# A change to a kernel

A Trainium2 kernel in Tile for eight cores. Each change is traced through the code before it is run; then its result is given, and at the end why.

## The inputs

From the reference program:

~~~python
kernel_name = 'mk_prb_d1_jaxref_r4_11a978'
~~~

The reference program's inputs, by name, type and shape, before any split over the cores:

~~~text
L0_attn_x: bfloat16 [1, 4096, 256]
L0_attn_wq: bfloat16 [256, 256]
L0_attn_wk: bfloat16 [256, 256]
L0_attn_wv: bfloat16 [256, 256]
L0_attn_wgq: bfloat16 [256, 128]
L0_attn_wgk: bfloat16 [256, 128]
L0_attn_wgv: bfloat16 [256, 128]
L0_attn_r_out_w: bfloat16 [128, 256]
L0_attn_gate_local_w: bfloat16 [16, 16]
L0_attn_gate_remote_w: bfloat16 [16, 16]
L0_attn_w_out: bfloat16 [256, 256]
L0_ffn_Wr: bfloat16 [8, 256]
L0_ffn_W1: bfloat16 [8, 1024, 256]
L0_ffn_W2: bfloat16 [8, 256, 1024]
L0_ffn_W3: bfloat16 [8, 1024, 256]
~~~

## The kernel

This version passes the check below. Lines that stand in the diff are not repeated here, as marked.

~~~python
# ... lines 1 to 3 stand in the diff
from concourse import mybir
G = [list(range(8))]
BF = mybir.dt.bfloat16
F32 = mybir.dt.float32
F16 = mybir.dt.float16
AF = mybir.ActivationFunctionType
OP = mybir.AluOpType
AX = mybir.AxisListType
C = 112
NE = 7
def input_shard_spec():
    s = ("core_a", "core_b", "hbm")
# ... lines 16 to 22 stand in the diff
    p = np.arange(128)[:, None]
    f = np.arange(128)[None, :]
    ident = (p == f).astype(np.float32)
    tri = (p <= f).astype(np.float32)
    ones = np.ones((128, 128), np.float32)
    poolm = np.zeros((128, 2), np.float32)
    poolm[:64, 0] = 1 / 64
    poolm[64:, 1] = 1 / 64
    i = np.arange(64)[None, :]
    band = ((p > i) & (p <= i + 64)).astype(np.float32)
    band2 = np.concatenate([band, band], 1)
    cb = np.concatenate([ident, tri, ones, band2, poolm], 1).astype(bf)
    tab = np.zeros((8, 128, 128 + 512), np.float32)
    t = np.arange(512)[None, :]
    for r in range(8):
        b0 = band2.copy()
        if r == 0:
# ... lines 40 to 121 stand in the diff
            for j in range(4):
                T.transpose(t[:, j * 128:(j + 1) * 128], xb[:, j, k * 128:(k + 1) * 128], ident)
            A.copy(xT[:, k, :], t[:])
        wrT = sb.tile([128, 2, 8], BF, name="wrT")
# ... lines 126 to 132 stand in the diff
        for j in range(4):
            for k in range(2):
                T.matmul(lg[:, j * 8:(j + 1) * 8], xT[:, k, j * 128:(j + 1) * 128], wrT[:, k, :], start=(k == 0), stop=(k == 1))
        swr = sb.tile([128, 8], F32, name="swr")
        V.tensor_copy(swr[:], lg[:, 32:40])
        l = sb.tile([128, 4, 8], F32, name="l")
# ... lines 139 to 145 stand in the diff
        oh = sb.tile([128, 4, 7], BF, name="oh")
        rev = cft[:, 9:37].rearrange("p (j e) -> p j e", j=4)
        V.tensor_reduce(mx[:], l[:, :, 1:8], AX.X, OP.max)
        V.tensor_tensor(w_[:], l[:, :, 1:8], mx[:].unsqueeze(2).to_broadcast([128, 4, 7]), OP.is_equal)
# ... lines 150 to 170 stand in the diff
        g0 = sb.tile([128, 4], F32, name="g0")
        ge = sb.tile([128, 4], F32, name="ge")
        ma = sb.tile([128, 4], F32, name="ma")
# ... lines 174 to 233 stand in the diff
            for eo in range(2):
                A.activation(Qeo[:, hh, :, eo, :], t[:].rearrange("p (n q) -> p n q", n=8), AF.Identity, scale=cft[:, eo:eo + 1])
            for lo, hi in ((0, 320), (320, 576)):
                t = ps((128, hi - lo))
# ... lines 238 to 324 stand in the diff
                T.matmul(sc[r][64 * eo:64 * eo + 64, :], GKT[32 * r:32 * r + 32, :], GQ[32 * r:32 * r + 32, eo, :], start=True, stop=True)
        pls = []
        for r in range(4):
            pe = sb.tile([128, 512], BF, name=f"pel{r}")
# ... lines 329 to 334 stand in the diff
            t = ps((128, 272))
            for jj in range(2):
                j = jp * 2 + jj
                for r in range(4):
                    T.matmul(t[:, jj * 136 + r * 34:jj * 136 + (r + 1) * 34], pls[r][:, j * 128:(j + 1) * 128],
                             GVx[:, r, :, :].rearrange("p e d -> p (e d)"), start=True, stop=True)
            tv = t[:].rearrange("p (j h d) -> p j h d", j=2, d=17)
            ls = rlsum[:, 2 * jp:2 * jp + 2, :]
            V.tensor_copy(ls, tv[:, :, :, 16])
            rl = wk.tile([128, 2, 8], F32, name="rl2")
            V.reciprocal(rl[:], ls)
# ... lines 346 to 402 stand in the diff
                T.matmul(a[:], wall[0][:, f, k * 128:(k + 1) * 128], own[:, k, :], start=(k == 0), stop=(k == 1))
            for k in range(2):
                T.matmul(b[:], wall[0][:, f, 256 + k * 128:384 + k * 128], own[:, k, :], start=(k == 0), stop=(k == 1))
# ... lines 406 to 422 stand in the diff
                a, b = ps((128, 4 * C)), ps((128, 4 * C))
                for i in range(4):
                    f = q * 4 + i
# ... lines 426 to 445 stand in the diff
            for i in range(2):
                cc.wait_inc(cc.sems[i], 16, acquire=[fin[i]])
        ov = out[0].rearrange("(r j p) d -> p r j d", r=8, p=128)
        for i in range(2):
            for jj in range(2):
                eng = nc.sync if jj == 0 else nc.scalar
                eng.dma_start(out=ov[:, :, 2 * i + jj, :], in_=fin[i][:, :, jj * 256:(jj + 1) * 256])
~~~

## The check

Each version is built for the chip and then run in the instruction-level simulator with its race detector on. The run must end, and the outputs must be finite and agree with the reference within bounds. A version can fail by a data race, a semaphore race, a deadlock, NaN or inf, wrong values, a read of memory that it has not written, or a refusal by the build. The simulator fills memory that was never written with NaN and refuses most reads of bytes that still belong to an earlier tile. Tile gives a tile its slot at its first write; tiles of one tag take their slots in the order in which the code first writes them, while other ready work may be reordered; a deadlock over slots is found when the kernel is built.

## Change 1, to the kernel above

~~~diff
--- before.py
+++ after.py
@@ -1,3 +1,4 @@
+from contextlib import ExitStack
 import numpy as np
 import ml_dtypes
 import concourse.bass as bass
@@ -16,7 +17,7 @@
     return {
         "L0_ffn_W1": (None, s, None),
         "L0_ffn_W3": (None, s, None),
-        "L0_ffn_W2": (None, None, s),
+        "L0_ffn_W2": (None, s, None),
     }
 def _consts():
     bf = ml_dtypes.bfloat16
@@ -40,82 +41,132 @@
             b0[:64] = 0
         tab[r, :, :128] = b0
         tab[r, :, 128:] = (p % 64) <= (r * 8 + t // 64)
-    ch = np.concatenate([np.broadcast_to(np.arange(C * NE)[None, :], (128, C * NE)), ident, ones], 1).astype(np.float16)
-    cf = np.zeros((128, 2 + NE + 28 + 1), np.float32)
+    cf = np.zeros((128, 46), np.float32)
     cf[:, 0] = 0.25 * ((np.arange(128) % 32) < 16)
     cf[:, 1] = 0.25 * ((np.arange(128) % 32) >= 16)
     cf[:, 2:2 + NE] = np.arange(128)[:, None] + C * np.arange(NE)[None, :]
     cf[:, 9:37] = np.tile(7 - np.arange(7), 4)[None, :]
     cf[:, 37] = -0.5
-    return cb, tab.astype(bf), ch, cf
+    cf[:, 38:46] = (np.arange(128)[:, None] // 16) == np.arange(8)[None, :]
+    return cb, tab.astype(bf), cf
 def kernel(tc, ins, outs):
     nc = tc.nc
     out = outs[0]
     V, A, P_, T = nc.vector, nc.scalar, nc.gpsimd, nc.tensor
     x = ins["L0_attn_x"][0]
-    cb, tab, ch, cf = _consts()
+    cb, tab, cf = _consts()
     cb_d = nc.inline_tensor(cb, name="cb_d")
     tab_d = nc.inline_tensor(tab, name="tab_d")
-    ch_d = nc.inline_tensor(ch, name="ch_d")
     cf_d = nc.inline_tensor(cf, name="cf_d")
     pid = nc.sync.partition_id()
     with tc.sbuf_pool(name="sb", bufs=1) as sb, tc.sbuf_pool(name="wk", bufs=2) as wk, \
             tc.psum_pool(name="ps", bufs=6) as pp, tc.psum_pool(name="pa", bufs=1) as pa:
         def ps(shape=(128, 512), dt=F32):
             return pp.tile(list(shape), dt, name="psb", tag="ps")
-        xb = sb.tile([128, 4, 256], BF, name="xb")
-        xh = sb.tile([64, 256], BF, name="xh")
-        nc.sync.dma_start(out=xb[:], in_=x[bass.ds(pid * 512, 512), :].rearrange("(j p) d -> p j d", p=128))
-        nc.sync.dma_start(out=xh[:], in_=x[bass.ds((pid * 512 + 4032) % 4096, 64), :])
         cbt = sb.tile([128, cb.shape[1]], BF, name="cbt")
         nc.scalar.dma_start(out=cbt[:], in_=cb_d[:, :])
         ident, tri, ones, band, poolm = cbt[:, 0:128], cbt[:, 128:256], cbt[:, 256:384], cbt[:, 384:512], cbt[:, 512:514]
         w13 = sb.tile([128, 2, 8, 256], BF, name="w13", tag="sA")
-        w1, w3 = w13[:, 0], w13[:, 1]
-        w2 = sb.tile([128, 8, 2, 128], BF, name="w2", tag="sB")
-        for s in (slice(0, 1), slice(1, 8)):
-            nc.sync.dma_start(out=w1[:, s], in_=ins["L0_ffn_W1"][s].rearrange("e f d -> f e d"))
-            nc.sync.dma_start(out=w3[:, s], in_=ins["L0_ffn_W3"][s].rearrange("e f d -> f e d"))
-            nc.sync.dma_start(out=w2[:, s], in_=ins["L0_ffn_W2"][s].rearrange("e (b p) f -> p e b f", p=128))
-        cft = sb.tile([128, cf.shape[1]], F32, name="cft")
-        nc.scalar.dma_start(out=cft[:], in_=cf_d[:, :])
-        wr = sb.tile([8, 256], BF, name="wr")
-        nc.scalar.dma_start(out=wr[:], in_=ins["L0_ffn_Wr"][:, :])
+        w2 = sb.tile([128, 2, 1024], BF, name="w2", tag="sB")
+        W1d, W3d = ins["L0_ffn_W1"], ins["L0_ffn_W3"]
+        W2d = ins["L0_ffn_W2"][:, :, :].rearrange("e d f -> (e d) f").rearrange("(g p) f -> p g f", p=128)
+        xb = sb.tile([128, 4, 256], BF, name="xb")
+        xh = sb.tile([64, 256], BF, name="xh")
         wts = {}
-        for nm in ("wq", "wk", "wv", "wgq", "wgk", "wgv", "w_out"):
+        def wload(eng, nm):
             d = ins["L0_attn_" + nm]
             t = sb.tile([128, 2, d.shape[1]], BF, name="t_" + nm)
-            nc.scalar.dma_start(out=t[:], in_=d[:, :].rearrange("(k p) n -> p k n", p=128))
+            eng.dma_start(out=t[:], in_=d[:, :].rearrange("(k p) n -> p k n", p=128))
             wts[nm] = t
-        rout = sb.tile([128, 256], BF, name="rout")
-        nc.gpsimd.dma_start(out=rout[:], in_=ins["L0_attn_r_out_w"][:, :])
-        gw = sb.tile([128, 2, 256], BF, name="gw")
-        for i, nm in enumerate(("gate_local_w", "gate_remote_w")):
-            nc.gpsimd.dma_start(out=gw[:, i, :], in_=ins["L0_attn_" + nm][:, :].rearrange("h d -> (h d)").unsqueeze(0).to_broadcast([128, 256]))
-        cht = sb.tile([128, ch.shape[1]], F16, name="cht")
-        nc.gpsimd.dma_start(out=cht[:], in_=ch_d[:, :])
-        io16, id16, on16 = cht[:, 0:C * NE], cht[:, C * NE:C * NE + 128], cht[:, C * NE + 128:C * NE + 256]
+        nc.scalar.dma_start(out=w13[:, 0, 0], in_=W1d[0])
+        nc.scalar.dma_start(out=w13[:, 1, 0], in_=W3d[0])
+        nc.sync.dma_start(out=xb[:], in_=x[bass.ds(pid * 512, 512), :].rearrange("(j p) d -> p j d", p=128))
+        nc.sync.dma_start(out=xh[:], in_=x[bass.ds((pid * 512 + 4032) % 4096, 64), :])
+        nc.sync.dma_start(out=w2[:, 0], in_=W2d[:, 0])
+        cft = sb.tile([128, cf.shape[1]], F32, name="cft")
+        nc.gpsimd.dma_start(out=cft[:], in_=cf_d[:, :])
+        wr = sb.tile([8, 256], BF, name="wr")
+        nc.gpsimd.dma_start(out=wr[:], in_=ins["L0_ffn_Wr"][:, :])
+        wload(nc.scalar, "wq")
+        wload(nc.scalar, "wk")
+        for s_ in (slice(1, 4), slice(4, 8)):
+            nc.sync.dma_start(out=w13[:, 0, s_], in_=W1d[s_].rearrange("e f d -> f e d"))
+            nc.sync.dma_start(out=w13[:, 1, s_], in_=W3d[s_].rearrange("e f d -> f e d"))
+            if s_.start == 1:
+                wload(nc.sync, "wv")
+                wload(nc.sync, "wgq")
+        nc.sync.dma_start(out=w2[:, 1], in_=W2d[:, 1])
+        gw = sb.tile([128, 2, 2], BF, name="gw")
+        with nc.allow_non_contiguous_dma(reason="tiny gate columns"):
+            for i, nm in enumerate(("gate_local_w", "gate_remote_w")):
+                nc.gpsimd.dma_start(out=gw[:, i, :], in_=ins["L0_attn_" + nm][:, :].rearrange("(k h) d -> (h d) k", k=2))
         tabt = sb.tile([128, 640], BF, name="tabt")
         nc.sync.dma_start(out=tabt[:], in_=tab_d[bass.ds(pid, 1), :, :].rearrange("o p f -> p (o f)"))
         lmask = tabt[:, 128:640]
+        for nm in ("wgk", "wgv", "w_out"):
+            wload(nc.sync, nm)
+        rout = sb.tile([128, 256], BF, name="rout")
+        nc.sync.dma_start(out=rout[:], in_=ins["L0_attn_r_out_w"][:, :])
         st = sb.tile([128, 5, 6], F32, name="st")
         mv = sb.tile([128, 5, 2], F32, name="mv")
         rs = sb.tile([128, 5], F32, name="rs")
         nh = sb.tile([128, 5], F32, name="nh")
         P_.memset(nh[:], -0.5)
-        P_.memset(mv[:], 0.0)
+        P_.memset(mv[:], 1.0)
+        P_.tensor_tensor(rs[:], mv[:, :, 1], nh[:], OP.pow)
+        mine = [sb.tile([128, 768], BF, name=f"mine{e}") for e in range(8)]
+        wall = [sb.tile([128, 8, 768], BF, name=f"wall{e}") for e in range(8)]
+        pl_mine = sb.tile([128, 2, 8], BF, name="pl_mine")
+        pl_all = sb.tile([128, 8, 16], BF, name="pl_all")
+        es = ExitStack()
+        cc = es.enter_context(tc.collective(replica_groups=G, shared_outs=[pl_all[:]] + [w[:] for w in wall], sems=9))
+        es.enter_context(tc.manual_schedule(engines={mybir.EngineType.PE, mybir.EngineType.Activation, mybir.EngineType.DVE}))
+        def w13T(e, evac):
+            t = ps((128, 512), BF)
+            for b in range(2):
+                T.transpose(t[:, b * 128:(b + 1) * 128], w13[:, 0, e, b * 128:(b + 1) * 128], ident)
+                T.transpose(t[:, 256 + b * 128:384 + b * 128], w13[:, 1, e, b * 128:(b + 1) * 128], ident)
+            evac(mine[e][:, 0:512], t[:])
+        def w2T(g, evac):
+            t = ps((128, 8, 4, 32), BF)
+            for f in range(8):
+                T.transpose(t[:, f].rearrange("p e d -> p (e d)"), w2[:, g, f * 128:(f + 1) * 128], ident)
+            for i in range(4):
+                evac(mine[g * 4 + i][:, 512:768].rearrange("p (f d) -> p f d", d=32), t[:, :, i, :])
+        def send(e):
+            cc.remote_dma_broadcast_einops(wall[e][:], mine[e][:], remote_sem=cc.sems[e], repeat="R p f -> S p R f")
+        def w2v(e, f):
+            return wall[e][:, :, 512 + f * 32:544 + f * 32]
+        w13T(0, A.copy)
+        V.bn_stats(st[:, 0, :], xb[:, 0, :])
+        V.bn_stats(st[:, 1, :], xb[:, 1, :])
+        w2T(0, A.copy)
+        send(0)
         for j in range(4):
-            V.bn_stats(st[:, j, :], xb[:, j, :])
+            if j >= 2:
+                V.bn_stats(st[:, j, :], xb[:, j, :])
             V.bn_aggr(mv[:, j, :], st[:, j, :])
         V.bn_stats(st[0:64, 4, :], xh[:])
         V.bn_aggr(mv[0:64, 4, :], st[0:64, 4, :])
-        P_.tensor_scalar(rs[:], mv[:, :, 1], 1e-5, None, OP.add)
+        V.tensor_scalar(rs[:], mv[:, :, 1], 1e-5, None, OP.add)
         P_.tensor_tensor(rs[:], rs[:], nh[:], OP.pow)
-        xn = sb.tile([128, 4, 256], BF, name="xn")
-        xnh = sb.tile([64, 256], BF, name="xnh")
-        for j in range(4):
-            V.tensor_scalar(xn[:, j, :], xb[:, j, :], mv[:, j, 0:1], rs[:, j:j + 1], OP.subtract, OP.mult)
-        V.tensor_scalar(xnh[:], xh[:], mv[0:64, 4, 0:1], rs[0:64, 4:5], OP.subtract, OP.mult)
+        io16 = sb.tile([128, C * NE], F16, name="io16")
+        P_.iota(io16[:], [[1, C * NE]], base=0, channel_multiplier=0, allow_small_or_imprecise_dtypes=True)
+        io16 = io16[:]
+        idon = sb.tile([128, 256], F16, name="idon")
+        P_.tensor_copy(idon[:, 0:128], ident)
+        P_.memset(idon[:, 128:256], 1.0)
+        id16, on16 = idon[:, 0:128], idon[:, 128:256]
+        Vx = sb.tile([128, 8, 16, 17], BF, name="Vx")
+        P_.memset(Vx[:, :, :, 16:17], 1.0)
+        mfull = sb.tile([128, 2, 4, 128], BF, name="mfull")
+        P_.tensor_copy(mfull[:, 0, 1:4, :], band.unsqueeze(1).to_broadcast([128, 3, 128]))
+        P_.tensor_copy(mfull[:, 1, :, :], band.unsqueeze(1).to_broadcast([128, 4, 128]))
+        P_.tensor_copy(mfull[:, 0, 0, :], tabt[:, 0:128])
+        GVx = sb.tile([128, 4, 2, 17], BF, name="GVx")
+        P_.memset(GVx[:], 0.0)
+        P_.memset(GVx[0:64, :, 0, 16:17], 1.0)
+        P_.memset(GVx[64:128, :, 1, 16:17], 1.0)
         xT = sb.tile([128, 2, 512], BF, name="xT")
         for k in range(2):
             t = ps(dt=BF)
@@ -126,7 +177,9 @@
         t = ps((128, 16), BF)
         for k in range(2):
             T.transpose(t[:, k * 8:(k + 1) * 8], wr[:, k * 128:(k + 1) * 128], ident[0:8, 0:8])
-        V.tensor_copy(wrT[:].rearrange("p k e -> p (k e)"), t[:])
+        A.copy(wrT[:].rearrange("p k e -> p (k e)"), t[:])
+        w13T(1, A.copy)
+        send(1)
         lg = ps((128, 64))
         for k in range(2):
             T.matmul(lg[:, 32:40], ones, wrT[:, k, :], start=(k == 0), stop=(k == 1))
@@ -139,7 +192,29 @@
         mb = mv[:, 0:4, 0:1].to_broadcast([128, 4, 8])
         V.tensor_tensor(l[:], mb, swr[:].unsqueeze(1).to_broadcast([128, 4, 8]), OP.mult)
         V.tensor_tensor(l[:], lg[:, 0:32].rearrange("p (j e) -> p j e", j=4), l[:], OP.subtract)
+        xn = sb.tile([128, 4, 256], BF, name="xn")
+        xnh = sb.tile([64, 256], BF, name="xnh")
+        for j in range(4):
+            V.tensor_scalar(xn[:, j, :], xb[:, j, :], mv[:, j, 0:1], rs[:, j:j + 1], OP.subtract, OP.mult)
+        V.tensor_scalar(xnh[:], xh[:], mv[0:64, 4, 0:1], rs[0:64, 4:5], OP.subtract, OP.mult)
         V.tensor_tensor(l[:], l[:], rs[:, 0:4].unsqueeze(2).to_broadcast([128, 4, 8]), OP.mult)
+        xnT = sb.tile([128, 2, 576], BF, name="xnT")
+        own = xnT[:, :, 64:576]
+        for k in range(2):
+            t = ps(dt=BF)
+            for j in range(4):
+                T.transpose(t[:, j * 128:(j + 1) * 128], xn[:, j, k * 128:(k + 1) * 128], ident)
+            V.tensor_copy(xnT[:, k, 64:576], t[:])
+        t = ps((128, 128), BF)
+        for k in range(2):
+            T.transpose(t[:, k * 64:(k + 1) * 64], xnh[:, k * 128:(k + 1) * 128], ident[0:64, 0:64])
+        A.copy(xnT[:, :, 0:64], t[:].rearrange("p (k t) -> p k t", k=2))
+        t = ps((128, 16))
+        for k in range(2):
+            for j in range(4):
+                T.matmul(t[:, k * 8 + 2 * j:k * 8 + 2 * j + 2], xn[:, j, k * 128:(k + 1) * 128], poolm, start=True, stop=True)
+        A.copy(pl_mine[:].rearrange("p k c -> p (k c)"), t[:])
+        cc.remote_dma_broadcast_einops(pl_all[:], pl_mine[:].rearrange("p k c -> p (k c)"), remote_sem=cc.sems[8], repeat="R p f -> S p R f")
         mx = sb.tile([128, 4], F32, name="mx")
         m2 = sb.tile([128, 4], F32, name="m2")
         w_ = sb.tile([128, 4, 7], F32, name="w_")
@@ -150,21 +225,10 @@
         V.tensor_tensor(w_[:], w_[:], rev, OP.mult)
         V.tensor_reduce(m2[:], w_[:], AX.X, OP.max)
         V.tensor_tensor(oh[:], rev, m2[:].unsqueeze(2).to_broadcast([128, 4, 7]), OP.is_equal)
-        pc = ps((128, 32))
-        T.matmul(pc[:, 0:28], tri, oh[:].rearrange("p j e -> p (j e)"), start=True, stop=False, skip_group_check=True)
-        for i in range(3):
-            n = 3 - i
-            T.matmul(pc[:, 7 * (i + 1):28].rearrange("p (j e) -> p j e", e=7), ones, oh[:, i:i + 1, :].to_broadcast([128, n, 7]),
-                     start=False, stop=(i == 2), skip_group_check=True)
         pos = sb.tile([128, 4], F32, name="pos")
         kb = sb.tile([128, 4], F32, name="kb")
         key = sb.tile([128, 4], F32, name="key")
-        V.tensor_tensor(w_[:], pc[:, 0:28].rearrange("p (j e) -> p j e", j=4), oh[:], OP.mult)
-        V.tensor_reduce(pos[:], w_[:], AX.X, OP.add)
         V.tensor_scalar(kb[:], m2[:], -float(C), float(7 * C - 1), OP.mult, OP.add)
-        V.tensor_scalar(key[:], pos[:], float(C), 1200.0, OP.is_gt, OP.mult)
-        V.tensor_tensor(key[:], key[:], pos[:], OP.add)
-        V.tensor_tensor(key[:], key[:], kb[:], OP.add)
         gx = sb.tile([128, 4, 8], F32, name="gx")
         pz = sb.tile([128, 4], F32, name="pz")
         pt = sb.tile([128, 4], F32, name="pt")
@@ -174,60 +238,9 @@
         V.tensor_tensor(ma[:], mx[:], l[:, :, 0], OP.max)
         P_.tensor_tensor(gx[:], l[:], ma[:].unsqueeze(2).to_broadcast([128, 4, 8]), OP.subtract)
         P_.tensor_tensor(pt[:], mx[:], ma[:], OP.subtract)
-        A.activation(gx[:], gx[:], AF.Exp)
-        A.activation(pt[:], pt[:], AF.Exp)
-        V.tensor_reduce(pz[:], gx[:], AX.X, OP.add)
-        V.reciprocal(pz[:], pz[:])
-        P_.tensor_tensor(g0[:], gx[:, :, 0], pz[:], OP.mult)
-        P_.tensor_tensor(ge[:], pt[:], pz[:], OP.mult)
-        P_.tensor_tensor(pz[:], g0[:], ge[:], OP.add)
-        P_.tensor_scalar(pz[:], pz[:], 1e-9, None, OP.max)
-        V.reciprocal(pz[:], pz[:])
-        P_.tensor_tensor(g0[:], g0[:], pz[:], OP.mult)
-        P_.tensor_tensor(ge[:], ge[:], pz[:], OP.mult)
-        mine = [sb.tile([128, 768], BF, name=f"mine{e}") for e in range(8)]
-        wall = [sb.tile([128, 8, 768], BF, name=f"wall{e}") for e in range(8)]
-        pl_mine = sb.tile([128, 2, 8], BF, name="pl_mine")
-        pl_all = sb.tile([128, 8, 16], BF, name="pl_all")
-        for e in range(8):
-            t = ps((128, 768), BF)
-            for b in range(2):
-                T.transpose(t[:, b * 128:(b + 1) * 128], w1[:, e, b * 128:(b + 1) * 128], ident)
-                T.transpose(t[:, 256 + b * 128:384 + b * 128], w3[:, e, b * 128:(b + 1) * 128], ident)
-                T.transpose(t[:, 512 + b * 128:640 + b * 128], w2[:, e, b, :], ident)
-            if e % 2 == 0:
-                V.tensor_copy(mine[e][:], t[:])
-            else:
-                A.copy(mine[e][:], t[:])
-        t = ps((128, 16))
-        for k in range(2):
-            for j in range(4):
-                T.matmul(t[:, k * 8 + 2 * j:k * 8 + 2 * j + 2], xn[:, j, k * 128:(k + 1) * 128], poolm, start=True, stop=True)
-        V.tensor_copy(pl_mine[:].rearrange("p k c -> p (k c)"), t[:])
-        with tc.collective(replica_groups=G, shared_outs=[pl_all[:]] + [w[:] for w in wall], sems=9) as cc:
-            def send(e):
-                cc.remote_dma_broadcast_einops(wall[e][:], mine[e][:], remote_sem=cc.sems[e], repeat="R p f -> S p R f")
-            send(0)
-            cc.remote_dma_broadcast_einops(pl_all[:], pl_mine[:].rearrange("p k c -> p (k c)"), remote_sem=cc.sems[8], repeat="R p f -> S p R f")
-            for e in range(1, 8):
-                send(e)
-            cc.wait_inc(cc.sems[8], 16, acquire=[pl_all[:]])
-            for e in range(8):
-                cc.wait_inc(cc.sems[e], 16, acquire=[wall[e][:]])
-        xnT = sb.tile([128, 2, 576], BF, name="xnT")
-        for k in range(2):
-            t = ps(dt=BF)
-            for j in range(4):
-                T.transpose(t[:, j * 128:(j + 1) * 128], xn[:, j, k * 128:(k + 1) * 128], ident)
-            V.tensor_copy(xnT[:, k, 64:576], t[:])
-        t = ps((128, 128), BF)
-        for k in range(2):
-            T.transpose(t[:, k * 64:(k + 1) * 64], xnh[:, k * 128:(k + 1) * 128], ident[0:64, 0:64])
-        V.tensor_copy(xnT[:, :, 0:64], t[:].rearrange("p (k t) -> p k t", k=2))
-        own = xnT[:, :, 64:576]
         Qeo = sb.tile([128, 2, 8, 2, 64], BF, name="Qeo")
         KT = sb.tile([128, 2, 576], BF, name="KT")
-        for hh in range(2):
+        def qk(hh):
             t = ps()
             for k in range(2):
                 T.matmul(t[:], wts["wq"][:, k, hh * 128:(hh + 1) * 128], own[:, k, :], start=(k == 0), stop=(k == 1))
@@ -238,87 +251,128 @@
                 for k in range(2):
                     T.matmul(t[:], wts["wk"][:, k, hh * 128:(hh + 1) * 128], xnT[:, k, lo:hi], start=(k == 0), stop=(k == 1))
                 V.tensor_copy(KT[:, hh, lo:hi], t[:])
-        Vx = sb.tile([128, 8, 16, 17], BF, name="Vx")
-        P_.memset(Vx[:, :, :, 16:17], 1.0)
-        for n2 in range(4):
+        def vproj(n2):
             t = ps()
             for i in range(2):
                 n = n2 * 2 + i
                 for k in range(2):
                     T.matmul(t[:, i * 256:(i + 1) * 256], xnT[:, k, 64 * n:64 * n + 128], wts["wv"][:, k, :], start=(k == 0), stop=(k == 1))
             V.tensor_copy(Vx[:, 2 * n2:2 * n2 + 2, :, 0:16], t[:].rearrange("p (n h d) -> p n h d", n=2, h=16))
-        GQ = sb.tile([128, 2, 512], BF, name="GQ")
-        t = ps()
-        for k in range(2):
-            T.matmul(t[:], wts["wgq"][:, k, :], own[:, k, :], start=(k == 0), stop=(k == 1))
-        for eo in range(2):
-            A.activation(GQ[:, eo, :], t[:], AF.Identity, scale=cft[:, eo:eo + 1])
-        Wg = sb.tile([128, 2, 32], BF, name="Wg")
-        gtmp = sb.tile([128, 2, 2, 256], F32, name="gtmp", tag="sC")
-        gred = sb.tile([128, 2, 32], F32, name="gred")
-        for i in range(2):
-            P_.tensor_tensor(gtmp[:, :, i, :], wts["wq"][:], gw[:, i, :].unsqueeze(1).to_broadcast([128, 2, 256]), OP.mult)
-        V.tensor_reduce(gred[:].rearrange("p k h -> p (k h)"), gtmp[:].rearrange("p k i (h d) -> p (k i h) d", d=16), AX.X, OP.add)
-        P_.tensor_copy(Wg[:], gred[:])
-        gts = sb.tile([128, 4, 32], F32, name="gts")
-        t = ps((128, 128))
-        for j in range(4):
-            for k in range(2):
-                T.matmul(t[:, j * 32:(j + 1) * 32], own[:, k, j * 128:(j + 1) * 128], Wg[:, k, :], start=(k == 0), stop=(k == 1))
-        A.activation(gts[:].rearrange("p j h -> p (j h)"), t[:], AF.Tanh, scale=0.5)
-        P_.tensor_scalar(gts[:], gts[:], 0.5, 0.5, OP.mult, OP.add)
-        mfull = sb.tile([128, 2, 4, 128], BF, name="mfull")
-        P_.tensor_copy(mfull[:, 0, 0, :], tabt[:, 0:128])
-        P_.tensor_copy(mfull[:, 0, 1:4, :], band.unsqueeze(1).to_broadcast([128, 3, 128]))
-        P_.tensor_copy(mfull[:, 1, :, :], band.unsqueeze(1).to_broadcast([128, 4, 128]))
+        def scores(bh, hh):
+            sc = [ps() for _ in range(4)]
+            for i in range(4):
+                n = bh * 4 + i
+                for r in range(4):
+                    T.matmul(sc[r][:, i * 128:(i + 1) * 128], KT[32 * r:32 * r + 32, hh, 64 * n:64 * n + 128],
+                             Qeo[32 * r:32 * r + 32, hh, n, :, :].rearrange("p e q -> p (e q)"), start=True, stop=True)
+            pes = []
+            for r in range(4):
+                pe = wk.tile([128, 4, 2, 64], BF, name="pe", tag="pe", bufs=6)
+                A.activation(pe[:].rearrange("p n e q -> p (n e q)"), sc[r][:], AF.Exp)
+                V.tensor_tensor(pe[:].rearrange("p n e q -> p n (e q)"), pe[:].rearrange("p n e q -> p n (e q)"), mfull[:, bh], OP.mult)
+                pes.append(pe)
+            return pes
+        def pvmm(bh, hh, pes, pv):
+            for r in range(4):
+                for i in range(4):
+                    n = bh * 4 + i
+                    for eo in range(2):
+                        h = hh * 8 + r * 2 + eo
+                        T.matmul(pv[64 * (n % 2):64 * (n % 2) + 64, i // 2, h * 17:h * 17 + 17], pes[r][:, i, eo, :], Vx[:, n, h, :],
+                                 start=True, stop=True)
         att = sb.tile([128, 4, 256], BF, name="att")
         lsum = sb.tile([128, 4, 16], F32, name="lsum")
-        for bh in range(2):
-            pv = pa.tile([128, 2, 512], F32, name="pv", tag="acc")
-            for hh in range(2):
-                sc = [ps() for _ in range(4)]
-                for i in range(4):
-                    n = bh * 4 + i
-                    for r in range(4):
-                        T.matmul(sc[r][:, i * 128:(i + 1) * 128], KT[32 * r:32 * r + 32, hh, 64 * n:64 * n + 128],
-                                 Qeo[32 * r:32 * r + 32, hh, n, :, :].rearrange("p e q -> p (e q)"), start=True, stop=True)
-                for r in range(4):
-                    pe = wk.tile([128, 4, 2, 64], BF, name="pe", tag="pe", bufs=5)
-                    A.activation(pe[:].rearrange("p n e q -> p (n e q)"), sc[r][:], AF.Exp)
-                    V.tensor_tensor(pe[:].rearrange("p n e q -> p n (e q)"), pe[:].rearrange("p n e q -> p n (e q)"), mfull[:, bh], OP.mult)
-                    for i in range(4):
-                        n = bh * 4 + i
-                        for eo in range(2):
-                            h = hh * 8 + r * 2 + eo
-                            T.matmul(pv[64 * (n % 2):64 * (n % 2) + 64, i // 2, h * 17:h * 17 + 17], pe[:, i, eo, :], Vx[:, n, h, :],
-                                     start=True, stop=True)
+        gts = sb.tile([128, 4, 2, 16], F32, name="gts")
+        def pvfin(bh, pv):
             pvv = pv[:, :, 0:272].rearrange("p j (h d) -> p j h d", d=17)
             ls = lsum[:, 2 * bh:2 * bh + 2, :]
             V.tensor_copy(ls, pvv[:, :, :, 16])
             rl = wk.tile([128, 2, 16], F32, name="rl")
             V.reciprocal(rl[:], ls)
-            V.tensor_tensor(rl[:], rl[:], gts[:, 2 * bh:2 * bh + 2, 0:16], OP.mult)
+            V.tensor_tensor(rl[:], rl[:], gts[:, 2 * bh:2 * bh + 2, 0, :], OP.mult)
             for jj in range(2):
                 V.tensor_tensor(att[:, 2 * bh + jj, :].rearrange("p (h d) -> p h d", d=16), pvv[:, jj, :, 0:16],
                                 rl[:, jj, :].unsqueeze(2).to_broadcast([128, 16, 16]), OP.mult)
+        qk(0)
+        w13T(2, A.copy)
+        send(2)
+        p00 = scores(0, 0)
+        pc = ps((128, 32))
+        T.matmul(pc[:, 0:28], tri, oh[:].rearrange("p j e -> p (j e)"), start=True, stop=False, skip_group_check=True)
+        for i in range(3):
+            n = 3 - i
+            T.matmul(pc[:, 7 * (i + 1):28].rearrange("p (j e) -> p j e", e=7), ones, oh[:, i:i + 1, :].to_broadcast([128, n, 7]),
+                     start=False, stop=(i == 2), skip_group_check=True)
+        A.activation(gx[:], gx[:], AF.Exp)
+        A.activation(pt[:], pt[:], AF.Exp)
+        qk(1)
+        V.tensor_tensor(w_[:], pc[:, 0:28].rearrange("p (j e) -> p j e", j=4), oh[:], OP.mult)
+        V.tensor_reduce(pos[:], w_[:], AX.X, OP.add)
+        V.tensor_scalar(key[:], pos[:], float(C), 1200.0, OP.is_gt, OP.mult)
+        V.tensor_tensor(key[:], key[:], pos[:], OP.add)
+        V.tensor_tensor(key[:], key[:], kb[:], OP.add)
+        p01 = scores(0, 1)
+        for n2 in range(4):
+            vproj(n2)
+        G2 = sb.tile([128, 2, 2, 8], BF, name="G2")
+        for hh in range(2):
+            for i in range(2):
+                P_.tensor_tensor(G2[:, hh, i, :], cft[:, 38:46], gw[:, i, hh:hh + 1].to_broadcast([128, 8]), OP.mult)
+        t = ps((128, 4, 2, 16))
+        for j in range(4):
+            for hh in range(2):
+                for eo in range(2):
+                    T.matmul(t[:, j, :, hh * 8:hh * 8 + 8], Qeo[:, hh, 2 * j:2 * j + 2, eo, :], G2[:, hh, :, :],
+                             start=(eo == 0), stop=(eo == 1))
+        A.activation(gts[:], t[:], AF.Tanh, scale=2.0)
+        P_.tensor_scalar(gts[:], gts[:], 0.5, 0.5, OP.mult, OP.add)
+        V.tensor_reduce(pz[:], gx[:], AX.X, OP.add)
+        V.reciprocal(pz[:], pz[:])
+        P_.tensor_tensor(g0[:], gx[:, :, 0], pz[:], OP.mult)
+        P_.tensor_tensor(ge[:], pt[:], pz[:], OP.mult)
+        P_.tensor_tensor(pz[:], g0[:], ge[:], OP.add)
+        P_.tensor_scalar(pz[:], pz[:], 1e-9, None, OP.max)
+        pv = pa.tile([128, 2, 512], F32, name="pv", tag="acc")
+        pvmm(0, 0, p00, pv)
+        w13T(3, A.copy)
+        send(3)
+        p10 = scores(1, 0)
+        pvmm(0, 1, p01, pv)
+        pvfin(0, pv)
+        GQ = sb.tile([128, 2, 512], BF, name="GQ")
+        t = ps()
+        for k in range(2):
+            T.matmul(t[:], wts["wgq"][:, k, :], own[:, k, :], start=(k == 0), stop=(k == 1))
+        for eo in range(2):
+            A.activation(GQ[:, eo, :], t[:], AF.Identity, scale=cft[:, eo:eo + 1])
+        cc.wait_inc(cc.sems[8], 16, acquire=[pl_all[:]])
         plc = sb.tile([128, 2, 64], BF, name="plc")
-        V.tensor_copy(plc[:].rearrange("p k (r c) -> p k r c", c=8), pl_all[:].rearrange("p r (k c) -> p k r c", c=8))
+        P_.tensor_copy(plc[:].rearrange("p k (r c) -> p k r c", c=8), pl_all[:].rearrange("p r (k c) -> p k r c", c=8))
+        p11 = scores(1, 1)
+        V.reciprocal(pz[:], pz[:])
+        P_.tensor_tensor(g0[:], g0[:], pz[:], OP.mult)
+        P_.tensor_tensor(ge[:], ge[:], pz[:], OP.mult)
+        S = sb.tile([128, 4, C * NE], BF, name="S")
+        dg = sb.tile([128, 4, 128], F16, name="dg")
+        for j in range(4):
+            V.tensor_scalar(S[:, j, :], io16, key[:, j:j + 1], None, OP.is_equal)
+            V.tensor_scalar(dg[:, j, :], id16, key[:, j:j + 1], None, OP.mult)
         GKT = sb.tile([128, 64], BF, name="GKT")
-        t = ps((128, 64))
-        for k in range(2):
-            T.matmul(t[:], wts["wgk"][:, k, :], plc[:, k, :], start=(k == 0), stop=(k == 1))
-        V.tensor_copy(GKT[:], t[:])
-        GVx = sb.tile([128, 4, 2, 17], BF, name="GVx")
-        P_.memset(GVx[:], 0.0)
-        P_.memset(GVx[0:64, :, 0, 16:17], 1.0)
-        P_.memset(GVx[64:128, :, 1, 16:17], 1.0)
-        t = ps((128, 128))
+        t = ps((128, 256))
+        for k in range(2):
+            T.matmul(t[:, 0:64], wts["wgk"][:, k, :], plc[:, k, :], start=(k == 0), stop=(k == 1))
         for eo in range(2):
             for k in range(2):
-                T.matmul(t[64 * eo:64 * eo + 64, :], plc[:, k, :], wts["wgv"][:, k, :], start=(k == 0), stop=(k == 1))
+                T.matmul(t[64 * eo:64 * eo + 64, 128:256], plc[:, k, :], wts["wgv"][:, k, :], start=(k == 0), stop=(k == 1))
+        V.tensor_copy(GKT[:], t[:, 0:64])
         for eo in range(2):
             V.tensor_copy(GVx[64 * eo:64 * eo + 64, :, eo, 0:16],
-                          t[64 * eo:64 * eo + 64, :].rearrange("p (r e d) -> p r e d", e=2, d=16)[:, :, eo, :])
+                          t[64 * eo:64 * eo + 64, 128:256].rearrange("p (r e d) -> p r e d", e=2, d=16)[:, :, eo, :])
+        w2T(1, V.tensor_copy)
+        w13T(4, V.tensor_copy)
+        send(4)
+        pv = pa.tile([128, 2, 512], F32, name="pv", tag="acc")
+        pvmm(1, 0, p10, pv)
         sc = [ps() for _ in range(4)]
         for r in range(4):
             for eo in range(2):
@@ -329,6 +383,17 @@
             A.activation(pe[:], sc[r][:], AF.Exp)
             V.tensor_tensor(pe[:], pe[:], lmask, OP.mult)
             pls.append(pe)
+        pvmm(1, 1, p11, pv)
+        pvfin(1, pv)
+        xg = sb.tile([128, 2, C * NE], BF, name="xg", tag="sC")
+        HC = C * NE // 2
+        def gather(k, hf, evac):
+            t = ps((128, HC))
+            for j in range(4):
+                T.matmul(t[:], xn[:, j, k * 128:(k + 1) * 128], S[:, j, hf * HC:(hf + 1) * HC], start=(j == 0), stop=(j == 3))
+            evac(xg[:, k, hf * HC:(hf + 1) * HC], t[:])
+        gather(0, 0, A.copy)
+        gather(1, 0, A.copy)
         rem = sb.tile([128, 4, 128], BF, name="rem")
         rlsum = sb.tile([128, 4, 8], F32, name="rlsum")
         for jp in range(2):
@@ -346,57 +411,54 @@
             for jj in range(2):
                 V.tensor_tensor(rem[:, 2 * jp + jj, :].rearrange("p (h d) -> p h d", d=16), tv[:, jj, :, 0:16],
                                 rl[:, jj, :].unsqueeze(2).to_broadcast([128, 8, 16]), OP.mult)
+        w13T(5, A.copy)
+        send(5)
+        gather(0, 1, A.copy)
+        gather(1, 1, A.copy)
+        w13T(6, A.copy)
+        send(6)
+        w13T(7, A.copy)
+        send(7)
+        for e in range(8):
+            cc.wait_inc(cc.sems[e], 16, acquire=[wall[e][:]])
         remT = sb.tile([128, 512], BF, name="remT")
-        t = ps(dt=BF)
-        for j in range(4):
-            T.transpose(t[:, j * 128:(j + 1) * 128], rem[:, j, :], ident)
-        A.copy(remT[:], t[:])
-        for jp in range(2):
-            t = ps()
-            for jj in range(2):
-                j = jp * 2 + jj
-                T.matmul(t[:, jj * 256:(jj + 1) * 256], remT[:, j * 128:(j + 1) * 128], rout[:], start=True, stop=True)
-            rg = wk.tile([128, 2, 16, 16], BF, name="rg")
-            for jj in range(2):
-                V.tensor_tensor(rg[:, jj], t[:, jj * 256:(jj + 1) * 256].rearrange("p (h d) -> p h d", d=16),
-                                gts[:, 2 * jp + jj, 16:32].unsqueeze(2).to_broadcast([128, 16, 16]), OP.mult)
-            V.tensor_tensor(att[:, 2 * jp:2 * jp + 2, :], att[:, 2 * jp:2 * jp + 2, :], rg[:].rearrange("p j h d -> p j (h d)"), OP.add)
         attT = sb.tile([128, 2, 512], BF, name="attT")
-        for k in range(2):
-            t = ps(dt=BF)
-            for j in range(4):
-                T.transpose(t[:, j * 128:(j + 1) * 128], att[:, j, k * 128:(k + 1) * 128], ident)
-            A.copy(attT[:, k, :], t[:])
         base = sb.tile([128, 4, 256], F32, name="base", tag="sB")
-        for jp in range(2):
-            t = ps()
-            for jj in range(2):
-                j = jp * 2 + jj
+        def tail_attn(step):
+            if step == 0:
+                t = ps(dt=BF)
+                for j in range(4):
+                    T.transpose(t[:, j * 128:(j + 1) * 128], rem[:, j, :], ident)
+                V.tensor_copy(remT[:], t[:])
+            elif step == 1:
+                for jp in range(2):
+                    t = ps()
+                    for jj in range(2):
+                        j = jp * 2 + jj
+                        T.matmul(t[:, jj * 256:(jj + 1) * 256], remT[:, j * 128:(j + 1) * 128], rout[:], start=True, stop=True)
+                    rg = wk.tile([128, 2, 16, 16], BF, name="rg")
+                    for jj in range(2):
+                        V.tensor_tensor(rg[:, jj], t[:, jj * 256:(jj + 1) * 256].rearrange("p (h d) -> p h d", d=16),
+                                        gts[:, 2 * jp + jj, 1, :].unsqueeze(2).to_broadcast([128, 16, 16]), OP.mult)
+                    V.tensor_tensor(att[:, 2 * jp:2 * jp + 2, :], att[:, 2 * jp:2 * jp + 2, :], rg[:].rearrange("p j h d -> p j (h d)"), OP.add)
+            elif step == 2:
                 for k in range(2):
-                    T.matmul(t[:, jj * 256:(jj + 1) * 256], attT[:, k, j * 128:(j + 1) * 128], wts["w_out"][:, k, :], start=(k == 0), stop=(k == 1))
-            V.tensor_tensor(base[:, 2 * jp:2 * jp + 2, :], t[:].rearrange("p (j d) -> p j d", j=2), xb[:, 2 * jp:2 * jp + 2, :], OP.add)
-        S = sb.tile([128, 4, C * NE], BF, name="S")
-        dg = sb.tile([128, 4, 128], F16, name="dg")
-        for j in range(4):
-            V.tensor_scalar(S[:, j, :], io16, key[:, j:j + 1], None, OP.is_equal)
-            V.tensor_scalar(dg[:, j, :], id16, key[:, j:j + 1], None, OP.mult)
-        xg = sb.tile([128, 2, C * NE], BF, name="xg", tag="sC")
-        HC = C * NE // 2
-        for k in range(2):
-            for hf in range(2):
-                t = ps((128, HC))
-                for j in range(4):
-                    T.matmul(t[:], xn[:, j, k * 128:(k + 1) * 128], S[:, j, hf * HC:(hf + 1) * HC], start=(j == 0), stop=(j == 3))
-                A.copy(xg[:, k, hf * HC:(hf + 1) * HC], t[:])
-        t = ps((C, 512))
-        for j in range(4):
-            T.matmul(t[:, j * 128:(j + 1) * 128], on16[:, 0:C], dg[:, j, :], start=True, stop=True)
+                    t = ps(dt=BF)
+                    for j in range(4):
+                        T.transpose(t[:, j * 128:(j + 1) * 128], att[:, j, k * 128:(k + 1) * 128], ident)
+                    V.tensor_copy(attT[:, k, :], t[:])
+            elif step == 3:
+                for jp in range(2):
+                    t = ps()
+                    for jj in range(2):
+                        j = jp * 2 + jj
+                        for k in range(2):
+                            T.matmul(t[:, jj * 256:(jj + 1) * 256], attT[:, k, j * 128:(j + 1) * 128], wts["w_out"][:, k, :], start=(k == 0), stop=(k == 1))
+                    V.tensor_tensor(base[:, 2 * jp:2 * jp + 2, :], t[:].rearrange("p (j d) -> p j d", j=2), xb[:, 2 * jp:2 * jp + 2, :], OP.add)
+        h0 = sb.tile([128, 8, 512], BF, name="h0", tag="sA")
         krow = sb.tile([C, 512], F16, name="krow")
-        V.tensor_copy(krow[:], t[:])
         ST = sb.tile([C, NE, 512], BF, name="ST")
-        for e in range(NE):
-            V.tensor_scalar(ST[:, e, :], krow[:], cft[0:C, 2 + e:3 + e], None, OP.is_equal)
-        h0 = sb.tile([128, 8, 512], BF, name="h0", tag="sA")
+        tail_attn(0)
         for f in range(8):
             a, b = ps(), ps()
             for k in range(2):
@@ -406,17 +468,25 @@
             sa = wk.tile([128, 512], BF, name="sa", tag="sa", bufs=3)
             A.activation(sa[:], a[:], AF.Silu)
             V.tensor_tensor(h0[:, f, :], b[:], sa[:], OP.mult)
+            if f in (1, 3, 5):
+                tail_attn((f + 1) // 2)
+            if f == 6:
+                t = ps((C, 512))
+                for j in range(4):
+                    T.matmul(t[:, j * 128:(j + 1) * 128], on16[:, 0:C], dg[:, j, :], start=True, stop=True)
+                A.copy(krow[:], t[:])
         for jp in range(2):
             t = ps()
             for jj in range(2):
                 j = jp * 2 + jj
                 for f in range(8):
-                    T.matmul(t[:, jj * 256:(jj + 1) * 256], h0[:, f, j * 128:(j + 1) * 128], wall[0][:, f, 512:768], start=(f == 0), stop=(f == 7))
+                    T.matmul(t[:, jj * 256:(jj + 1) * 256], h0[:, f, j * 128:(j + 1) * 128], w2v(0, f), start=(f == 0), stop=(f == 7))
             for jj in range(2):
                 j = jp * 2 + jj
                 V.scalar_tensor_tensor(base[:, j, :], t[:, jj * 256:(jj + 1) * 256], g0[:, j:j + 1], base[:, j, :], OP.mult, OP.add)
         acc = pa.tile([128, 4, 256], F32, name="acc", tag="acc")
-        for e in range(NE):
+        hs = {}
+        def up(e):
             W = wall[e + 1]
             h = wk.tile([128, 8, C], BF, name="h", tag="h", bufs=2)
             for q in range(2):
@@ -426,20 +496,35 @@
                     for dst, o in ((a, 0), (b, 256)):
                         for k in range(2):
                             T.matmul(dst[:, i * C:(i + 1) * C], W[:, f, o + k * 128:o + (k + 1) * 128], xg[:, k, e * C:(e + 1) * C], start=(k == 0), stop=(k == 1))
-                sa = wk.tile([128, 4 * C], BF, name="sa2", tag="sa2", bufs=3)
+                sa = wk.tile([128, 4 * C], BF, name="sa2", tag="sa", bufs=3)
                 A.activation(sa[:], a[:], AF.Silu)
                 V.tensor_tensor(h[:, q * 4:(q + 1) * 4, :].rearrange("p f c -> p (f c)"), b[:], sa[:], OP.mult)
+            V.tensor_scalar(ST[:, e, :], krow[:], cft[0:C, 2 + e:3 + e], None, OP.is_equal)
+            hs[e] = h
+        ys = {}
+        def down(e):
             y = ps((C, 256))
             for f in range(8):
-                T.matmul(y[:], h[:, f, :], W[:, f, 512:768], start=(f == 0), stop=(f == 7))
+                T.matmul(y[:], hs[e][:, f, :], w2v(e + 1, f), start=(f == 0), stop=(f == 7))
             ysb = wk.tile([C, 256], BF, name="ysb", tag="ysb", bufs=2)
             A.copy(ysb[:], y[:])
+            ys[e] = ysb
+        def comb(e):
             for j in range(4):
-                T.matmul(acc[:, j, :], ST[:, e, j * 128:(j + 1) * 128], ysb[:], start=(e == 0 and j % 2 == 0), stop=(e == NE - 1), skip_group_check=True)
+                T.matmul(acc[:, j, :], ST[:, e, j * 128:(j + 1) * 128], ys[e][:], start=(e == 0 and j % 2 == 0), stop=(e == NE - 1), skip_group_check=True)
+        up(0)
+        for e in range(NE):
+            if e + 1 < NE:
+                up(e + 1)
+            down(e)
+            if e:
+                comb(e - 1)
+        comb(NE - 1)
         ob = [sb.tile([128, 2, 256], BF, name=f"ob{i}") for i in range(2)]
         fin = [wall[1 + i][:, :, 0:512] for i in range(2)]
         for j in range(4):
             V.scalar_tensor_tensor(ob[j // 2][:, j % 2, :], acc[:, j, :], ge[:, j:j + 1], base[:, j, :], OP.mult, OP.add)
+        es.close()
         with tc.collective(replica_groups=G, shared_outs=fin, sems=2) as cc:
             for i in range(2):
                 cc.remote_dma_broadcast_einops(fin[i], ob[i][:].rearrange("p j d -> p (j d)"), remote_sem=cc.sems[i], repeat="R p f -> S p R f")
~~~

### Trace

1. The diff, in order:
- `ExitStack` import; the `L0_ffn_W2` spec moves its shard from dim 2 to dim 1.
- `_consts` drops `ch` and widens `cf` to 46 columns (38:46 hold a 16-partition group indicator).
- Loads are reordered; `w2` becomes [128, 2, 1024] in tag "sB"; `gw` becomes [128, 2, 2].
- `mv` is memset to 1.0 and an early `pow` is added; `mine`, `wall`, `pl_mine`, `pl_all` move up.
- `tc.collective` with 9 semaphores and `tc.manual_schedule` over PE, Activation and DVE are entered on `es`.
- Helpers `w13T`, `w2T`, `send`, `w2v`; `io16`, `idon`, `mfull`, `Vx` ones and `GVx` are built on GpSimd.
- `xnT` and the pooled send move up; the `pc` work and gate exponentials move later.
- Attention is split into `qk`, `vproj`, `scores`, `pvmm`, `pvfin`; tag "pe" goes from 5 to 6 bufs, tag "ps" stays at 6, "acc" at 1.
- `gts` comes from `Qeo` and `G2`; the waits on `cc.sems` are spread out.
- Gather, tail and expert loops are interleaved as `tail_attn`, `up`, `down`, `comb`; "sa2" joins tag "sa".
- `es.close()` precedes the final collective.

2. W2 layout. Is the new shard read consistently? Per core W2 is 8 x 32 x 1024, so `(e d)` has 256 rows, giving two groups of 128 partitions with four experts each. `w2T` transposes eight [128, 128] blocks into `t[128, 8, 4, 32]` of BF16, 2048 bytes, one bank. `mine[g * 4 + i][:, 512:768]` receives (f, d) with d = 32. `w2v(e, f)` takes 32 columns from each of 8 ranks, 256 output columns in rank order. Consistent.

3. `rs` before its statistics. The early `P_.tensor_tensor(rs[:], mv[:, :, 1], nh[:], OP.pow)` reads memset values, 1.0 to the power -0.5. Partitions 64..127 of `mv[:, 4]` keep 1.0, so the later pow stays finite. Closed.

4. Gate algebra. `Qeo` carries 0.25 times q, masked by `eo`. The two `eo` matmuls sum to the whole 0.25 q; `G2` places `gw` by the indicator p // 16. Tanh with `scale=2.0` gives 2.0 x 0.25 = 0.5 of the former logit, matching the old `scale=0.5`. `gts` indices `0, :` and `1, :` replace 0:16 and 16:32. No fault.

5. Order under the new context. `es.enter_context(tc.manual_schedule(engines={... PE, ... Activation, ... DVE}))` names the three engines that do the attention work, and it closes only at `es.close()`. Its implementation is not printed; read by its name, each of these engines takes instructions in the order written. The Trainium skill's PSUM page states that ScalarE and VectorE queues are strict FIFO and that matmuls start and complete in program order, so a blocked instruction at the head holds those behind it.

6. "pe" slots by hand. The tile is `wk.tile([128, 4, 2, 64], BF, name="pe", tag="pe", bufs=6)`, first written by `A.activation(... AF.Exp)`.
- `p00 = scores(0, 0)`: r = 0..3 take slots 0..3. These are appended to `pes` and last read by `pvmm(0, 0, p00, pv)`.
- `p01 = scores(0, 1)`: r = 0, 1 take slots 4, 5. Then r = 2 is the seventh tile.
Has any of the first six been released there? The text between holds `pc`, two gate exponentials, `qk(1)` and the key arithmetic; none reads `pe` and no `pvmm` stands there. The first release is after the r = 0 matmuls of `pvmm(0, 0, p00, pv)`, which stand after the call to `scores(0, 1)`, `vproj`, `G2` and `gts`.

7. Could PE run ahead to that `pvmm` while Activation holds? PE needs no "pe" slot for `vproj`, so its progress is followed.
- The scores matmuls of p01 fill four "ps" slots; r = 0 and 1 are evacuated by Exp, r = 2 and 3 stay held.
- `vproj(0..3)` needs four more "ps" slots, 2 + 4 = 6, so these can all be written.
- Their evacuation is `V.tensor_copy(Vx[:, 2 * n2:2 * n2 + 2, :, 0:16], ...)` on DVE. Ahead of it on DVE stands `V.tensor_tensor(pe[:]..., mfull[:, bh], OP.mult)` for r = 2, which reads what the blocked Exp has not written.
- The gate tile `t = ps((128, 4, 2, 16))` is then a seventh live "ps" tile, and PE stops at it.

8. Does the cycle depend on the "ps" count? No. Even with a slot for the gate tile, `pvmm(0, 0, ...)` reads `Vx[:, n, h, :]` for n = 0..3, written by the DVE copies of `vproj(0)` and `vproj(1)`. The circle is: Activation Exp for p01 r = 2 waits for a "pe" slot; the slot waits for PE's `pvmm(0, 0)` r = 0; that waits for DVE's `Vx` copies; those stand behind DVE's mult for p01 r = 2; that waits for the Exp. Every edge is present on each core and independent of timing.

9. Is there a way out by reordering? Only if DVE took the `Vx` copies before the mult, which the manual schedule over these engines excludes. The old code called the `pe` matmuls inside the r loop, with one tile consumed per trip, and ran without this context, so 5 sufficed there. The new text has p00 + p01, and later p01 + p10, eight tiles alive at once against 6.

10. Remaining places. In "ps", the h0 loop holds a, b and one tail tile, 3 of 6. The "acc" tag is rewritten only after each `pvfin`. `h` with 2 bufs holds e and e + 1, and `down(e)` precedes `up(e + 2)`. `ysb` with 2 bufs: `comb(e - 1)` precedes the copy of e + 1. `h0` reuses "sA" after `w13T(7)`. `base` reuses "sB" after `w2T(1)`. Waits on `cc.sems[e]` each expect 16 from a single broadcast. None of these fails.

11. Weighing. The "pe" shortage is met on every schedule that honours the manual order, at the seventh Exp, before any output exists. No competing fault was found. The forecast is a deadlock over slots, found when the kernel is built; the residual doubt is how strictly the manual context fixes order.

Verdict before the run: it deadlocks (chance of passing: 9 in 100).

### Result

The version was refused by the build.

~~~text
AssertionError: matmul: the stationary operand (lhsT) lowers to [[2048, 128], [128, 2], [1, 64]], which must be a [K, M] pattern with exactly one free dimension (got 3 dims including the partition dim); slice or rearrange lhsT so its free dims merge (the compiler back end: "RHS AP can only have one free dimension")
~~~

## Trying a fix

The message names a stationary operand [[2048, 128], [128, 2], [1, 64]]. Qeo is [128, 2, 8, 2, 64]: 2048 elements a row, 128 between blocks n, 64 between eo. The gate matmul's Qeo[:, hh, 2 * j:2 * j + 2, eo, :] skips the other eo half between its two blocks, so its dims cannot merge. Change 1 added that line; the other printed stationary operands have one free dimension. Each matmul must take one block n, shaped [128, 64], and write its 64 partitions of t, as pvmm does; relaying Qeo would disturb scores. The refusal comes before slots are placed, so it hides steps 6 to 8: p00 and p01, later p01 and p10, keep eight pe tiles alive against bufs=6. That count becomes 8.

~~~diff
--- before.py
+++ after.py
@@ -268,5 +268,5 @@
             pes = []
             for r in range(4):
-                pe = wk.tile([128, 4, 2, 64], BF, name="pe", tag="pe", bufs=6)
+                pe = wk.tile([128, 4, 2, 64], BF, name="pe", tag="pe", bufs=8)
                 A.activation(pe[:].rearrange("p n e q -> p (n e q)"), sc[r][:], AF.Exp)
                 V.tensor_tensor(pe[:].rearrange("p n e q -> p n (e q)"), pe[:].rearrange("p n e q -> p n (e q)"), mfull[:, bh], OP.mult)
@@ -322,7 +322,8 @@
         for j in range(4):
             for hh in range(2):
-                for eo in range(2):
-                    T.matmul(t[:, j, :, hh * 8:hh * 8 + 8], Qeo[:, hh, 2 * j:2 * j + 2, eo, :], G2[:, hh, :, :],
-                             start=(eo == 0), stop=(eo == 1))
+                for nn in range(2):
+                    for eo in range(2):
+                        T.matmul(t[64 * nn:64 * nn + 64, j, :, hh * 8:hh * 8 + 8], Qeo[:, hh, 2 * j + nn, eo, :], G2[:, hh, :, :],
+                                 start=(eo == 0), stop=(eo == 1))
         A.activation(gts[:], t[:], AF.Tanh, scale=2.0)
         P_.tensor_scalar(gts[:], gts[:], 0.5, 0.5, OP.mult, OP.add)
~~~

The stationary operand lowers to [[2048, 128], [1, 64]], and partition 64 * nn + q is still token q of block 2j + nn. Each pair of eo matmuls closes before the next starts. Eight pe slots break the circle of steps 6 to 8 and add 2048 bytes a partition, to roughly 210,000 of about 212,992. Risks are that space total and w2v, a three-dimensional moving operand written into a two-dimensional output. Chance of passing: 66 in 100.

The patched version passed the check.

The run confirms that the patched version builds and gives right values in the simulator; it was not run on a chip. The split cures the refusal. Each gate matmul now covers 64 tokens instead of 128, so 32 gate matmuls replace 16. Putting `eo` outside the blocks in `Qeo` would also let the gate slice merge, but `scores` flattens `e` and `q` of one block with `rearrange` and would have to be rewritten. No run tested the split with `bufs=6`, so the need for 8 is unproven.

## Why change 1 failed

The rule that decides is that, outside DoubleRow, a stationary operand has exactly one free dimension once the free dims that can merge have merged; it comes from the message. Before the change the gate matmul took `own[:, k, j * 128:(j + 1) * 128]` as its stationary operand, one contiguous run of tokens, and `Qeo` served only as a moving operand. The slot shortage of steps 6 to 9 is a separate, likely fault, which the build never reached.

On a chip. The build refuses this version, so no program exists and nothing reaches a chip.

The trace in hindsight. Step 4 went wrong. It checked the gate's values and closed with "No fault", assuming the operands legal without writing out the steps of the sliced `Qeo`. The matmul is newly added, so its `lhsT` needed that look.

Steps 6 to 9 describe a "pe" shortage. The count of eight tiles against `bufs=6` is right, and the patched version has `bufs=8`, so it lacks that shortage. That the shortage would have deadlocked the build is likely, but not run.

Step 11's "No competing fault was found" reports a search that missed one: the forecast of a slot deadlock overlooked an operand that the build refuses first.

To carry over. When a change adds a matmul whose stationary operand is a slice of a multi-dimensional tile, write out its steps and counts and check that the free dimensions merge into one.
